# A change to a kernel

A Trainium2 kernel in raw Bass for eight cores. Each change is traced through the code before it is run; then its result is given, and at the end why.

## The inputs

From the reference program:

~~~python
kernel_name = 'mk_seq_postln_d1_jaxref_1024_0634b2'
def setup_inputs(seed: int = 0):
    np.random.seed(seed)
    _w = jnp.asarray
    def _L0_attn_setup():
        import jax, jax.numpy as jnp
        import numpy as np
        B, S, E, H, D = (2, 2048, 1024, 16, 64)
        key = jax.random.key(seed)
        ks = jax.random.split(key, 9)
        sc = 0.02
        return {'x': jax.random.normal(ks[0], (B, S, E), dtype=jnp.float32), 'Wq': jax.random.normal(ks[1], (H, E, D), dtype=jnp.float32) * sc, 'bq': jax.random.normal(ks[2], (H, D), dtype=jnp.float32) * sc, 'Wk': jax.random.normal(ks[3], (H, E, D), dtype=jnp.float32) * sc, 'bk': jax.random.normal(ks[4], (H, D), dtype=jnp.float32) * sc, 'Wv': jax.random.normal(ks[5], (H, E, D), dtype=jnp.float32) * sc, 'bv': jax.random.normal(ks[6], (H, D), dtype=jnp.float32) * sc, 'Wo': jax.random.normal(ks[7], (E, E), dtype=jnp.float32) * sc, 'bo': jax.random.normal(ks[8], (E,), dtype=jnp.float32) * sc}
    _L0_attn_in = _L0_attn_setup()
    def _L0_ffn_setup():
        import jax, jax.numpy as jnp
        import numpy as np
        DIM = 1024
        HIDDEN = 3072
        SCALE = 1.0 / 127.0
        def _dequant(w_int, dtype):
            return w_int.astype(dtype) * jnp.asarray(SCALE, dtype)
        key = jax.random.key(seed)
        k_x, k_g, k_u, k_d = jax.random.split(key, 4)
        x = jax.random.normal(k_x, (4, 2048, DIM), dtype=jnp.float32)
        w_gate = jax.random.randint(k_g, (HIDDEN, DIM), -127, 128, dtype=jnp.int32)
        w_up = jax.random.randint(k_u, (HIDDEN, DIM), -127, 128, dtype=jnp.int32)
        w_down = jax.random.randint(k_d, (DIM, HIDDEN), -127, 128, dtype=jnp.int32)
        return {'x': x, 'w_gate': w_gate, 'w_up': w_up, 'w_down': w_down}
    _L0_ffn_in = _L0_ffn_setup()
    _d = {
        "L0_attn_x": _L0_attn_in["x"],
        "L0_attn_Wq": _L0_attn_in["Wq"],
        "L0_attn_bq": _L0_attn_in["bq"],
        "L0_attn_Wk": _L0_attn_in["Wk"],
        "L0_attn_bk": _L0_attn_in["bk"],
        "L0_attn_Wv": _L0_attn_in["Wv"],
        "L0_attn_bv": _L0_attn_in["bv"],
        "L0_attn_Wo": _L0_attn_in["Wo"],
        "L0_attn_bo": _L0_attn_in["bo"],
        "L0_ffn_w_gate": _L0_ffn_in["w_gate"],
        "L0_ffn_w_up": _L0_ffn_in["w_up"],
        "L0_ffn_w_down": _L0_ffn_in["w_down"],
    }
    _x0 = _d["L0_attn_x"]
    _d["L0_attn_x"] = jax.random.normal(jax.random.fold_in(jax.random.key(seed), 1), (4, 4096, 1024), dtype=_x0.dtype)
    del _x0
    return _d
~~~

## The kernel

This version passes the check below. Parts that the changes do not touch are left out, as marked.

~~~python
import itertools
import numpy as np
import ml_dtypes
from contextlib import ExitStack
import concourse.bass as bass
import concourse.mybir as mybir
from concourse.bass_utils import run_bass_kernel_spmd
F32 = mybir.dt.float32
BF16 = mybir.dt.bfloat16
I32 = mybir.dt.int32
AF = mybir.ActivationFunctionType
ALU = mybir.AluOpType
SEQ, EMB, NHEAD, DHEAD, HID = 4096, 1024, 16, 64, 3072
NPAIR, NEC, NHC = 8, 8, 24
NTC = SEQ // 128
NQ = 2176
SCALE = 0.125
FS2 = 1.0 / (127.0 * 127.0)
EPS = 1e-5
NSLOT = 11
STEP = 2
LAG = 16
PROJECTED = 7
NROWS = 7
NOUT = 4
SBUF0 = 16512
KB = 1024
class Role:
    def __init__(self, rows, sets, parts, ny2):
        self.rows = rows
        self.n = sum(b - a for a, b in rows)
        self.keys = max(b for _, b in rows)
        self.chunks = self.keys // 128
        self.xblocks = [(k, min(512, self.keys - k)) for k in range(0, self.keys, 512)]
        self.blocks = []
        self.spans = []
        q0 = 0
        for a, b in rows:
            self.blocks += [(q0 + r - a, min(256, b - r), r // 128) for r in range(a, b, 256)]
            for a1, b1 in ((a, min(b, 1024)), (max(a, 1024), b)):
                self.spans += [(q0 + r - a, min(512, b1 - r)) for r in range(a1, b1, 512)]
            q0 += b - a
        self.sets = sets
        self.nset = sum(sets)
        self.parts = parts
        self.ny2 = ny2
    def key(self, q):
        for a, b in self.rows:
            if q < b - a:
                return a + q
            q -= b - a
ROLES = (Role(((768, 2944),), (9, 8), (384, 512), 3),
         Role(((0, 768), (2944, 4096)), (8, 7), (512, 448), 4))
class Plan:
    SCORES, PRODUCTS, CHANGE, EXP, MASK, EVICT, DIVIDE, STATS, NORM = 1, 0.28, 0.5, 4.72, 1.5, 3.5, 3.2, 3.6, 4
    LINK = 1.2
    def __init__(self, role):
        self.role = role
        self.quarters = []
        self.block_end = []
        for p in range(NPAIR):
            for b, (_, n, k0) in enumerate(role.blocks):
                for kc in range(k0 + n // 128):
                    for qt in range(max(kc - k0, 0), n // 128):
                        self.quarters.append((p, b, kc, qt))
                self.block_end.append(len(self.quarters) - 1)
        n = len(self.quarters)
        self.tiles = [range(h, min(h + 4, n)) for h in range(0, n, 4)]
        ends = sorted({t[-1] for t in self.tiles} | set(self.block_end))
        self.pv_count = {h: i + 1 for i, h in enumerate(ends)}
        self.steps = -(-len(self.tiles) // STEP)
        self.masked = {}
        self.for_scores = {}
        self.for_products = {}
        self.need = {}
        for h, (p, b, kc, qt) in enumerate(self.quarters):
            if self.diagonal(h):
                self.masked.setdefault(h // 4, len(self.masked))
            span = b if p == 0 else max(j for j, (q0, _) in enumerate(role.spans) if q0 <= role.blocks[b][0])
            for u in (('K', p, kc // 4), ('Q', p, span)):
                if u not in self.need:
                    self.for_scores.setdefault(h, []).append(u)
                    self.need[u] = h // (4 * STEP)
            u = ('V', p // 2, kc // 2)
            if u not in self.need:
                self.for_products.setdefault(h, []).append(u)
                self.need[u] = h // (4 * STEP) + 1
        self.units = []
        self.unit_no = {}
        self.first_of = set()
        self.bank = []
        self.before = []
# ... lines 93 to 97 left out
        self.pass_end = []
        q0 = 0
        for half, part in enumerate(role.parts):
            q1 = q0 + 128 * role.sets[half]
            parts = range(q0, q1, part)
            early = range(4) if half == 0 else range(0)
            for q in parts:
                self.waves += [(half * NHC + i, q, part) for i in early]
            for i in range(len(early), NHC):
                self.waves += [(half * NHC + i, q, part) for q in parts]
            self.pass_end.append(len(self.waves) - 1)
            q0 = q1
        first = self._first_units()
        for i, u in enumerate(first):
            self._unit(*u, bank=i % 3)
        self.nfirst = len(first)
        self._attention()
        self._network()
    def size(self, u):
        if u[0] == 'K':
            return self.role.xblocks[u[2]][1] // 64
        if u[0] == 'Q':
            return self.q_rows(u)[1] // 64
        if u[0] == 'V':
            return 4 * len(self.v_chunks(u))
        return dict(W=8, Y=24, T=2)[u[0]]
    def q_rows(self, u):
        return self.role.blocks[u[2]][:2] if u[1] == 0 else self.role.spans[u[2]]
    def v_chunks(self, u):
        return range(2 * u[2], min(2 * u[2] + 2, self.role.chunks))
    def diagonal(self, h):
        _, b, kc, qt = self.quarters[h]
        return kc == self.role.blocks[b][2] + qt
    def _first_units(self):
        if self.role is ROLES[0]:
            return [('K', 0, 0), ('V', 0, 0), ('V', 0, 1), ('K', 1, 0), ('K', 0, 1), ('Q', 0, 0), ('V', 0, 2),
                    ('V', 0, 3)]
        out = []
        for i in range(7):
            out += [('K', 0, i), ('V', 0, 2 * i), ('V', 0, 2 * i + 1)]
            if i == 0:
                out += [('K', 1, 0), ('Q', 0, 0), ('Q', 0, 1)]
            else:
                out += [('K', 1, i)]
            if i == 1:
                out += [('Q', 0, 2)]
        return out + [('Q', 0, 3)]
    def _attention(self):
        n, nb = len(self.tiles), len(self.role.blocks)
        shares = self._shares()
        norms = {}
# ... lines 149 to 154 left out
        def on_dve(when, long, what):
            nonlocal dve
            for x in sorted(x for x in later if x[0] <= when):
                later.remove(x)
                dve = max(dve, x[0]) + x[1]
                self.dve.append(x[2])
                if x[2][0] == 'M':
                    mask_end[x[2][1]] = dve + self.LINK
            if what:
                dve = max(dve, when) + long
                self.dve.append(what)
            return dve + self.LINK
        def seen(h):
            m = h // 4
            if not self.diagonal(h):
                return exp_end[m] + self.LINK
            if m not in mask_end:
                when, long, _ = next(x for x in later if x[2] == ('M', m))
                return max(dve, when) + long + self.LINK
            return mask_end[m]
        for g in range(self.steps):
            here = range(STEP * g, min(STEP * g + STEP, n))
            begin = max(clock, exp_end.get(STEP * g - 3, 0))
            for m in here:
                clock = max(clock, exp_end.get(m - 3, 0)) + self.SCORES
                act = exp_end[m] = max(act, clock) + self.EXP
                self.pe.append(('S', m))
                self.act.append(('X', m))
                if m in self.masked:
                    later.append((act + self.LINK, self.MASK * sum(self.diagonal(h) for h in self.tiles[m]),
                                  ('M', m)))
            for qt in norms.get(g - 1, ()):
                self.act.append(('R', qt))
                later.append((act + 4, self.NORM, ('N', qt)))
            clock += self.CHANGE
            for m in range(max(STEP * g - STEP, 0), STEP * g):
                ready += self.tiles[m]
            queue = list(shares.get(g, ()))
            while queue or ready and (clock < begin + STEP * self.EXP or len(ready) > LAG):
                on_dve(clock, 0, None)
                may_u = queue and (queue[0][1] > 0 or clock >= bank_free)
                p_time = 0
                if ready:
                    p_time = seen(ready[0])
                    if self._first(ready[0]):
                        p_time = max(p_time, o_free)
                may_p = ready and clock >= p_time
                border = any(self._first(h) for h in ready[1:])
                if not may_u and not may_p:
                    if not queue and self._first(ready[0]) and g < self.steps - 1:
                        break
                    clock = min(([bank_free] if queue else []) + ([p_time] if ready else []))
                elif may_u and not (may_p and border):
                    u, first, last = queue.pop(0)
                    if first == 0:
                        self._new(*u)
                        done = self.quarters[ready[0]] if ready else self.quarters[4 * STEP * g]
                        assert u[0] != 'V' or done[0] >= 2 * u[1] - 2, u
                        assert u[0] != 'W' or ('P', self.block_end[nb * 7 + u[1] // 2]) in self.pe, u
                    no = self.unit_no[u]
                    self.pe.append(('U', (no, first, last)))
                    clock += last - first
                    if last == self.size(u):
                        bank_free = on_dve(clock + self.LINK, self.EVICT, ('E', no))
                        if u[0] == 'W':
                            later.append((dve + 0.1, self.STATS, ('A', no)))
                        if u[0] == 'W' and u[2] == 1:
                            norms.setdefault(g, []).append(u[1])
                else:
                    h = ready.pop(0)
                    block = self._products(h)
                    clock += self.PRODUCTS
                    if block is not None:
                        o_free = on_dve(clock + self.LINK, self.DIVIDE, ('D', block))
            clock += self.CHANGE
        self.late_p = ready + [h for m in here for h in self.tiles[m]]
        on_dve(max([x[0] for x in later], default=0), 0, None)
        done = {what for what in self.dve if what[0] == 'N'}
        self.late = [qt for g in sorted(norms) for qt in norms[g] if ('N', qt) not in done]
    def _first(self, h):
        return self.quarters[h][2:] == (0, 0)
    def _products(self, h):
        self.pe.append(('P', h))
        if h not in self.block_end:
            return None
        return self.block_end.index(h)
    def _shares(self):
        out = {}
        nb = len(self.role.blocks)
        def last_step(p):
            return self.block_end[nb * p + nb - 1] // (4 * STEP)
        units = []
        for u, need in self.need.items():
            if u in self.unit_no:
                continue
            kind, a, i = u
            first = 0
            if kind in 'KQ' and a >= 2:
                first = last_step(a - 2)
            elif kind == 'V' and a >= 2:
                first = last_step(2 * a - 3) + 5
            units.append((first, need, u))
        begin = last_step(NPAIR - 2) + PROJECTED
        units = [(first, min(need, begin), u) for first, need, u in units]
        self._spread(out, sorted(units, key=lambda x: x[1]), range(begin))
        rows = []
        for qt in range(NROWS):
            first = self.block_end[nb * (NPAIR - 1) + qt // 2] // (4 * STEP) + 6
            rows += [(first, self.steps, ('W', qt, 0)), (first, self.steps, ('W', qt, 1))]
            if qt:
                rows.append((first, self.steps, ('T', qt - 1)))
        self._spread(out, rows, range(begin, self.steps))
        return out
    def _spread(self, out, units, steps):
        units = list(units)
        flow = [self.size(u) for _, _, u in units]
        left = 0
        needs = [need for _, need, _ in units]
        now, done = None, 0
        for g in steps:
            here = out[g] = []
            total, rate = 0, 0.0
            for need, size in zip(needs, flow):
                total += size
                rate = max(rate, total / max(need - g, 1))
            left += rate
            for k, size in enumerate(flow):
                part = min(size, rate)
                flow[k] -= part
                rate -= part
            while now or units:
                must = (now or units[0])[1] <= g + 1
                if not now:
                    may = [x for x in units if x[0] <= g]
                    if not may or left < 2 and not must:
                        break
                    now = may[0]
                    units.remove(now)
                size = self.size(now[2])
                share = size - done if must or left >= size - done - 2.5 or size < 8 else 4
                here.append((now[2], done, done + share))
                done += share
                left -= share
                if done < size:
                    break
                assert g < now[1], (g, now)
                now, done = None, 0
                if left < 8 and not (units and units[0][1] <= g + 1):
                    break
        assert not units and not now
    def _waves(self, *ws):
        for w in ws:
            self.pe.append(('G', w))
            self.act.append(('G', w))
            self.dve.append(('H', w))
    def _network(self):
        role = self.role
        ring = itertools.cycle((4, 3, 0))
        def unit(*u):
            self._unit(*u, bank=next(ring))
# ... lines 315 to 321 left out
        for qt in self.late:
# ... lines 323 to 325 left out
        w = 0
        for qt in range(NROWS, role.nset):
            if qt > NROWS:
                unit('W', qt, 0)
# ... lines 330 to 334 left out
            w += 1
        unit('T', role.nset - 2)
        self.dve.append(('N', role.nset - 1))
        self._waves(w, w + 1, w + 2)
        unit('T', role.nset - 1)
        w += 3
        q0 = 0
        for half in range(2):
            self._waves(*range(w, self.pass_end[half] + 1))
            w = self.pass_end[half] + 1
            for qt in range(q0, q0 + role.sets[half]):
                unit('Y', qt, 0)
                if qt > q0:
                    self.dve.append(('N', role.nset + qt - 1))
                unit('Y', qt, 1)
                self.act.append(('R', role.nset + qt))
            if half == 0:
                self._waves(w)
                w += 1
            self.dve.append(('N', role.nset + qt))
            q0 += role.sets[half]
    def _new(self, *unit, bank=0):
        no = self.unit_no[unit] = len(self.units)
        if unit[:2] not in {u[:2] for u in self.units}:
            self.first_of.add(unit)
        self.units.append(unit)
        self.bank.append(bank)
        self.before.append(self.last_in[bank])
        self.last_in[bank] = no
        return no
    def _unit(self, *unit, bank=0):
        u = self._new(*unit, bank=bank)
        self.pe.append(('U', (u, 0, self.size(unit))))
        self.dve.append(('E', u))
        if unit[0] in 'WY':
            self.dve.append(('A', u))
    def done(self, *unit):
        return self.unit_no[unit] + 1
    def all_done(self, kind, a):
        return max(no for no, u in enumerate(self.units) if u[:2] == (kind, a)) + 1
def build():
    nc = bass.Bass("TRN2", target_bir_lowering=False)
    es = ExitStack()
    d = {}
    for name, shape, dt in [
        ('x', (8, 128, NEC, 512), F32), ('xq', (NQ, EMB), F32),
        ('wq', (NPAIR, 128, NEC, 128), F32), ('wk', (NPAIR, 128, NEC, 128), F32),
        ('wv', (4, 128, NEC, 256), F32), ('wo', (128, NPAIR, EMB), F32),
        ('bq', (128, NPAIR), F32), ('bk', (128, NPAIR), F32),
        ('bo', (128, EMB), F32), ('bv', (128, 4, 256), F32),
        ('wg', (NHC, 128, NEC, 128), I32), ('wu', (NHC, 128, NEC, 128), I32),
        ('wd', (128, NHC, EMB), I32),
        ('mk', (128, 128), BF16), ('ident', (128, 128), BF16), ('role', (1, 1), I32),
    ]:
        d[name] = nc.dram_tensor(name, list(shape), dt, kind="ExternalInput").ap()
    y = nc.dram_tensor('y', [NQ, EMB], F32, kind="ExternalOutput").ap()
    es.enter_context(nc.sbuf_tensor('arena', [128, 207 * KB], mybir.dt.uint8))
    ps_s = [es.enter_context(nc.psum_tensor(f'ps_s{i}', [128, 2, 512], F32)) for i in range(3)]
    ps_u = es.enter_context(nc.psum_tensor('ps_u', [128, 512], F32))
    bank_o = es.enter_context(nc.psum_tensor('bank_o', [128, 512], F32))
    ps_o = bank_o[:, 0:260].rearrange("p (q h f) -> p q h f", q=2, h=2)
    unit_banks = [ps_u[:], ps_s[2][:, 0, :], ps_s[2][:, 1, :], ps_s[0][:, 0, :], ps_s[0][:, 1, :]]
    def sem(name):
        return es.enter_context(nc.semaphore(name))
# ... lines 399 to 432 left out
    def place(name, kb, shape, dt):
        return nc.alloc_sbuf_tensor_at(name, list(shape), dt, offset=SBUF0 + int(kb * KB))
    wgb = place('wgb', 80, [128, 4, NEC, 128], BF16)
    wub = place('wub', 88, [128, 4, NEC, 128], BF16)
    V2 = place('V2', 96, [128, 2, NTC, 4, 65], BF16)
    wo_sb = place('wo_sb', 96, [128, NPAIR, EMB], BF16)
    x01 = place('x01', 80, [128, NEC, 1024], BF16)
    wq_sb = place('wq_sb', 152.5, [128, 2, NEC, 128], BF16)
    wk_sb = place('wk_sb', 156.5, [128, 2, NEC, 128], BF16)
    wv_sb = place('wv_sb', 160.5, [128, 2, NEC, 256], BF16)
    xq_sb = [place(f'xq_sb{i}', kb, [128, EMB], F32)
             for i, kb in enumerate((160.5, 164.5, 191.5, 195.5, 199.5, 64, 68, 72, 76, 52, 56, 60))]
    PT = place('PT', 168.5, [128, NSLOT, 2, 512], BF16)
    o_nat = place('o_nat', 203.5, [128, NOUT, 2, 128], BF16)
    gs = place('gs', 203.5, [128, 2, 512], BF16)
    ident = place('ident_sb', 206, [128, 128], BF16)
    mask_sb = place('mask_sb', 206.25, [128, 128], BF16)
    bv_sb = place('bv_sb', 199.5, [128, 4, 256], F32)
    rec = place('rec', 206.5, [128, 2, 2, 2], F32)
    bq_sb = place('bq_sb', 206.6875, [128, NPAIR], F32)
    bk_sb = place('bk_sb', 206.71875, [128, NPAIR], F32)
    eps_sb = place('eps_sb', 206.75, [128, 1], F32)
    st = place('st', 206.78125, [128, 2, 2, 6], F32)
    mv = place('mv', 206.875, [128, 2, 2], F32)
    ln_sb = place('ln_sb', 206.90625, [128, 2, 1], F32)
    rs = place('rs', 206.9375, [128, 2, 1], F32)
    consts = [('bq', bq_sb), ('bk', bk_sb), ('mk', mask_sb), ('ident', ident)]
    def programs(r):
        role = ROLES[r]
        plan = Plan(role)
        nq, ny2, nblock = role.n, role.ny2, len(role.blocks)
        ntile = len(plan.tiles)
        rows_pass = 128 * max(role.sets)
        def place(name, kb, shape, dt):
            return nc.alloc_sbuf_tensor_at(f'{name}_{r}', list(shape), dt, offset=SBUF0 + int(kb * KB))
        o_allT = place('o_allT', 0, [128, NPAIR, nq], BF16)
        x1T = place('x1T', 0, [128, NEC, nq], BF16)
        x2 = place('x2', (34, 32)[r], [128, NEC, role.keys - 1024], BF16)
        x1 = place('x1', (34, 32)[r], [128, role.nset, EMB], BF16)
        y2 = place('y2', (68, 64)[r], [128, ny2, EMB], F32)
        y1 = place('y1', (124, 129)[r], [128, 2, (1280, EMB)[r]], F32)[:, :, 0:EMB]
        hT = place('hT', 96, [128, NHC, rows_pass], BF16)
        K2T = place('K2T', 129, [128, 2, role.keys], BF16)
        Q2T = place('Q2T', (140.5, 145)[r], [128, 2, nq], BF16)
        wd_sb = place('wd_sb', (150, 144)[r], [128, NHC, EMB], BF16)
        def xT(ec, k, n):
            return x01[:, ec, k:k + n] if k + n <= 1024 else x2[:, ec, k - 1024:k + n - 1024]
        def hslot(hc):
            return (hc + 8) % NHC
        def pass_row(q):
            return q if q < 128 * role.sets[0] else q - 128 * role.sets[0]
        def xq_slot(qt):
            return qt if qt < 12 else qt - 8
        def block_rows(b):
            return b // nblock, *role.blocks[b % nblock][:2]
        def ot_count(b):
            return 16 * (b // NOUT + 1)
        def sync_program(sp):
            for b in range(NPAIR * nblock):
                sp.wait_ge(sem_o, b + 1)
                p, q, n = block_rows(b)
                sp.dma_start(o_allT[:, p, q:q + n].rearrange("p (q k) -> p q k", k=128),
                             o_nat[:, b % NOUT, 0:n // 128].rearrange("p q f -> p (q f)"),
                             transpose=True).then_inc(sem_ot[b % NOUT], 16)
            last = role.nset - 1
            for j in range(last):
                sp.wait_ge(sem_n, role.nset + j + 1)
                sp.dma_start(y[j * 128:(j + 1) * 128], y2[:, j % ny2]).then_inc(sem_y[j % ny2], 16)
            sp.wait_ge(sem_n, role.nset + last + 1)
            sp.dma_start(y[last * 128:(last + 1) * 128, 0:512], y2[:, last % ny2, 0:512]).then_inc(sem_last[0], 16)
            for i in range(ny2):
                sp.wait_ge(sem_y[i], 16 * len(range(i, last, ny2)))
        def gpsimd_program(pool):
            def load_qk(p):
                if p >= 2:
                    pool.wait_ge(sem_unit, plan.all_done('K', p - 2))
                    pool.wait_ge(sem_unit, plan.all_done('Q', p - 2))
                pool.dma_start(wk_sb[:, p % 2], d['wk'][p]).then_inc(sem_wk[p % 2], 16)
                pool.dma_start(wq_sb[:, p % 2], d['wq'][p]).then_inc(sem_wq[p % 2], 16)
            def load_v(g):
                if g >= 2:
                    pool.wait_ge(sem_unit, plan.all_done('V', g - 2))
                pool.dma_start(wv_sb[:, g % 2], d['wv'][g]).then_inc(sem_wv[g % 2], 16)
            def load_x(b):
                k, n = role.xblocks[b]
                pool.dma_start(x2[:, :, k - 1024:k + n - 1024], d['x'][b][:, :, 0:n]).then_inc(sem_xin[b], 16)
            def load_bo(qt):
                pool.dma_start(xq_sb[xq_slot(qt)][:], d['bo']).then_inc(sem_bo[xq_slot(qt)], 16)
            def add_rows(qt):
                slot = xq_slot(qt)
                pool.wait_ge(sem_bo[slot], 16 * (qt // 12 + 1))
                pool.dma_start(xq_sb[slot][:], d['xq'][qt * 128:(qt + 1) * 128],
                               accum_op=ALU.add).then_inc(sem_xq[slot], 16)
            def load_gu(i):
                if i >= 4:
                    pool.wait_ge(sem_u, max(w for w, x in enumerate(plan.waves) if x[0] == i - 4) + 1)
                hc = i % NHC
                pool.dma_start(wgb[:, i % 4], d['wg'][hc]).then_inc(sem_wgu[i % 4], 16)
                pool.dma_start(wub[:, i % 4], d['wu'][hc]).then_inc(sem_wgu[i % 4], 16)
# ... lines 532 to 534 left out
            for a in range(2):
                pool.memset(V2[:, a, :, :, 64:65], 1.0).then_inc(sem_preset, 1)
            for b in range(3, len(role.xblocks)):
                load_x(b)
            if r == 0:
# ... lines 540 to 545 left out
            load_v(3)
            for p in range(4, NPAIR):
                load_qk(p)
            pool.wait_ge(sem_pv, plan.pv_count[plan.block_end[nblock * 6 - 1]])
            pool.dma_start(wo_sb[:], d['wo']).then_inc(sem_wo, 16)
            pool.wait_ge(sem_ev, plan.all_done('V', 3))
# ... lines 552 to 561 left out
            for qt in range(5, 12):
                add_rows(qt)
            for qt in range(12, role.nset):
                pool.wait_ge(sem_ev, plan.done('W', xq_slot(qt), 1))
                load_bo(qt)
                add_rows(qt)
            def load_wd(c):
                pool.dma_start(wd_sb[:, 4 * c:4 * c + 4], d['wd'][:, 4 * c:4 * c + 4]).then_inc(sem_wd, 16)
            pool.wait_ge(sem_pv, len(plan.pv_count))
            for c in range(3):
                load_wd(c)
            load_gu(4)
            for c in range(3, 6):
                load_wd(c)
                load_gu(2 + c)
            for i in range(8, 2 * NHC):
                load_gu(i)
        def tensor_program(pe):
            def busy(n):
                for _ in range(n):
                    pe.matmul(ps_s[0][:, 0, :], PT[:, 0, 0, 0:128], PT[:, 0, 0, :], start=True, stop=True)
            seen_exp = seen_ev = seen_o = seen_ot = 0
            def project(unit, ps, first, last):
                kind, a, i = unit
                size = plan.size(unit)
                if kind == 'K':
                    if first == 0:
                        if unit in plan.first_of:
                            pe.wait_ge(sem_wk[a % 2], 16 * (a // 2 + 1))
# ... lines 591 to 594 left out
                    k, n = role.xblocks[i]
                    for ec in range(NEC * first // size, NEC * last // size):
                        if a == 0 and i == 0 and ec % 2 == 0:
                            if ec:
                                busy(5)
                            pe.wait_ge(sem_x0[ec // 2], 16)
                        inst = pe.matmul(ps[:, 0:n], wk_sb[:, a % 2, ec, :], xT(ec, k, n),
                                         start=(ec == 0), stop=(ec == NEC - 1))
                elif kind == 'Q':
                    q0, n = plan.q_rows(unit)
                    k = role.key(q0)
                    if first == 0:
                        if unit in plan.first_of:
                            pe.wait_ge(sem_wq[a % 2], 16 * (a // 2 + 1))
                        if a == 0 and k + n > 512:
                            pe.wait_ge(sem_xin[(k + n - 1) // 512], 16)
                    for ec in range(NEC * first // size, NEC * last // size):
                        inst = pe.matmul(ps[:, 0:n], wq_sb[:, a % 2, ec, :], xT(ec, k, n),
                                         start=(ec == 0), stop=(ec == NEC - 1))
                else:
                    if first == 0 and unit in plan.first_of:
                        if a == 0:
                            busy(8)
                        pe.wait_ge(sem_wv[a % 2], 16 * (a // 2 + 1))
                    for j in range(2 * first, 2 * last):
                        h, ec = j // NEC, j % NEC
                        c = 2 * i + h
                        inst = pe.matmul(ps[:, h * 256:(h + 1) * 256],
                                         xT(ec, c * 128, 128),
                                         wv_sb[:, a % 2, ec, :],
                                         start=(ec == 0), stop=(ec == NEC - 1))
                return inst
            def rows_out(unit, ps, first, last):
                nonlocal seen_ot
                _, qt, half = unit
                if unit == ('W', 0, 0):
                    pe.wait_ge(sem_wo, 16)
                b = nblock * 7 + qt // 2
                if b >= seen_ot:
                    seen_ot = b + 1
                    if qt == 0:
                        for i in range(b - NOUT + 1, b):
                            pe.wait_ge(sem_ot[i % NOUT], ot_count(i))
                    pe.wait_ge(sem_ot[b % NOUT], ot_count(b))
                for hdc in range(first, last):
                    inst = pe.matmul(ps, o_allT[:, hdc, qt * 128:(qt + 1) * 128],
                                     wo_sb[:, hdc, half * 512:(half + 1) * 512],
                                     start=(hdc == 0), stop=(hdc == NPAIR - 1))
                return inst
            def transposed(qt, ps):
                pe.wait_ge(sem_n, qt + 1)
                out = ps.bitcast(BF16).rearrange("p (e k) -> p e k", k=128)
                for ec in range(NEC):
                    inst = pe.transpose(out[:, ec, :], x1[:, qt, ec * 128:(ec + 1) * 128], ident[:])
                return inst
            def down(unit, ps):
                _, qt, half = unit
                if qt == 0 and half == 0:
                    pe.wait_ge(sem_wd, 16 * 6)
                if half == 0:
                    last = max(w for w, (i, q, n) in enumerate(plan.waves)
                               if q <= 128 * qt + 127 < q + n and i % NHC == NHC - 1)
                    pe.wait_ge(sem_h, last + 1)
                q = pass_row(128 * qt)
                for hc in range(NHC):
                    inst = pe.matmul(ps, hT[:, hslot(hc), q:q + 128],
                                     wd_sb[:, hc, half * 512:(half + 1) * 512],
                                     start=(hc == 0), stop=(hc == NHC - 1))
                return inst
            def scores(m):
                nonlocal seen_exp, seen_ev
                if m - 2 > seen_exp:
                    seen_exp = m - 2
                    pe.wait_ge(sem_exp, m - 2)
# ... lines 669 to 672 left out
                while h <= plan.tiles[m][-1]:
                    p, b, kc, qt = plan.quarters[h]
                    n = 2 if h < plan.tiles[m][-1] and plan.quarters[h + 1][:3] == (p, b, kc) else 1
                    for k in range(n):
                        for u in plan.for_scores.get(h + k, ()):
                            if plan.done(*u) > seen_ev:
                                seen_ev = plan.done(*u)
                                pe.wait_ge(sem_ev, plan.done(*u))
                    c, q = 128 * (h % 4), role.blocks[b][0] + 128 * qt
                    for i in range(2):
                        rows = slice(64 * i, 64 * i + 64)
                        inst = pe.matmul(ps_s[m % 3][:, i, c:c + 128 * n],
                                         K2T[rows, p % 2, kc * 128:(kc + 1) * 128],
                                         Q2T[rows, p % 2, q:q + 128 * n],
                                         start=True, stop=True, tile_position=(64 * i, 0))
                    h += n
                inst.then_inc(sem_s, 1)
            def products(h):
# ... lines 691 to 693 left out
                if h == 0:
                    pe.wait_ge(sem_preset, 3)
                if kc == 0 and qt == 0 and nblock * p + b > seen_o:
                    seen_o = nblock * p + b
                    pe.wait_ge(sem_o, nblock * p + b)
                for u in plan.for_products.get(h, ()):
                    if plan.done(*u) > seen_ev:
                        seen_ev = plan.done(*u)
                        pe.wait_ge(sem_ev, plan.done(*u))
                if plan.diagonal(h):
                    if not any(plan.diagonal(k) for k in range(4 * m, h)):
                        seen_exp = max(seen_exp, m + 1)
                        pe.wait_ge(sem_mask, plan.masked[m] + 1)
                elif m + 1 > seen_exp:
# ... lines 708 to 717 left out
            def wave(w):
                nonlocal seen_ev
                i, q, n = plan.waves[w]
                hc = i % NHC
                if w == 0:
                    pe.wait_ge(sem_exp, ntile)
                if w == min(k for k, x in enumerate(plan.waves) if x[0] == i):
                    pe.wait_ge(sem_wgu[i % 4], 32 * (i // 4 + 1))
                if hc == 0 and plan.done('T', (q + n - 1) // 128) > seen_ev:
# ... lines 727 to 740 left out
            for what, no in plan.pe:
                if what == 'U':
                    no, first, last = no
                    unit, ps = plan.units[no], unit_banks[plan.bank[no]]
                    if first == 0 and plan.before[no] is not None and plan.before[no] + 1 > seen_ev:
                        seen_ev = plan.before[no] + 1
                        pe.wait_ge(sem_ev, seen_ev)
                    if first == 0 and plan.bank[no] >= 3 and (ntile - 1) // 3 * 3 + 1 > seen_exp:
                        seen_exp = (ntile - 1) // 3 * 3 + 1
                        pe.wait_ge(sem_exp, seen_exp)
                    if unit[0] == 'W':
                        inst = rows_out(unit, ps, first, last)
                    elif unit[0] == 'T':
                        inst = transposed(unit[1], ps)
                    elif unit[0] == 'Y':
                        inst = down(unit, ps)
                    else:
                        inst = project(unit, ps, first, last)
                    if last == plan.size(unit):
                        inst.then_inc(sem_unit, 1)
                elif what == 'S':
                    scores(no)
                elif what == 'P':
                    products(no)
                else:
                    wave(no)
        def scalar_program(act):
            act.wait_ge(sem_preset, 3)
            for what, no in plan.act:
# ... lines 770 to 775 left out
                elif what == 'R':
# ... lines 777 to 780 left out
                    act.activation(rs[:, no % 2], ln_sb[:, no % 2], AF.Exp,
                                   scale=-0.5).then_inc(sem_rs, 1)
                else:
                    if no < 2:
                        for b in range(NPAIR * nblock - NOUT, NPAIR * nblock):
                            if b % NOUT // 2 == no:
                                act.wait_ge(sem_ot[b % NOUT], ot_count(b))
# ... lines 788 to 791 left out
                    act.activation(gs[:, no % 2, 0:n], ps_s[1 + no % 2][:, 0, 0:n], AF.Silu,
                                   scale=1.0 / 127.0).then_inc(sem_silu, 1)
            last = role.nset - 1
            act.wait_ge(sem_n, 2 * role.nset + 1)
            act.dma_start(y[last * 128:(last + 1) * 128, 512:EMB], y2[:, last % ny2, 512:EMB]).then_inc(sem_last[1], 16)
        def vector_program(dve):
            def project(unit, ps):
# ... lines 799 to 803 left out
                elif kind == 'Q':
                    q, n = plan.q_rows(unit)
                    dve.tensor_scalar(Q2T[:, a % 2, q:q + n], ps[:, 0:n],
                                      bq_sb[:, a:a + 1], None, ALU.add).then_inc(sem_ev, 1)
                else:
                    c = plan.v_chunks(unit)
                    if a < 2 and unit in plan.first_of:
                        dve.wait_ge(sem_bv[a], 16)
                    dve.tensor_add(V2[:, a % 2, c[0]:c[-1] + 1, :, 0:64],
                                   ps[:, 0:256 * len(c)].rearrange("p (c h f) -> p c h f", h=4, f=64),
                                   bv_sb[:, a].rearrange("p (h f) -> p h f", f=64).unsqueeze(1)
                                   .broadcast_to([128, len(c), 4, 64])).then_inc(sem_ev, 1)
            def normalised(b):
                dve.wait_ge(sem_pv, plan.pv_count[plan.block_end[b]])
                n = block_rows(b)[2] // 128
                dve.reciprocal(rec[:, b % 2, 0:n], ps_o[:, 0:n, :, 64]).then_inc(sem_rec, 1)
                if b >= NOUT:
                    dve.wait_ge(sem_ot[b % NOUT], ot_count(b - NOUT))
                dve.wait_ge(sem_rec, b + 1)
                dve.tensor_mul(o_nat[:, b % NOUT, 0:n].rearrange("p q (h f) -> p q h f", f=64),
                               ps_o[:, 0:n, :, 0:64],
                               rec[:, b % 2, 0:n].unsqueeze(3).broadcast_to([128, n, 2, 64])).then_inc(sem_o, 1)
            def statistics(row, half, norm):
                dve.bn_stats(st[:, norm % 2, half, :], row).then_inc(sem_bn, 1)
                if half == 1:
                    dve.wait_ge(sem_bn, 2 * norm + 2)
                    dve.bn_aggr(mv[:, norm % 2, :], st[:, norm % 2]).then_inc(sem_mv, 1)
            def rows_out(unit, ps, no):
                _, qt, half = unit
                cols = slice(half * 512, (half + 1) * 512)
                if half == 0:
                    dve.wait_ge(sem_xq[xq_slot(qt)], 16 * (qt // 12 + 1))
                    if qt >= 2:
                        dve.wait_ge(sem_n, qt - 1)
                dve.tensor_add(y1[:, qt % 2, cols], ps, xq_sb[xq_slot(qt)][:, cols]).then_inc(sem_ev, 1)
            def down(unit, ps, no):
                _, qt, half = unit
                cols = slice(half * 512, (half + 1) * 512)
                if half == 0 and qt >= ny2:
                    dve.wait_ge(sem_y[qt % ny2], 16 * (qt // ny2))
                dve.scalar_tensor_tensor(y2[:, qt % ny2, cols], ps, FS2, x1[:, qt, cols],
                                         ALU.mult, ALU.add).then_inc(sem_ev, 1)
            dve.wait_ge(sem_const, 16 * len(consts))
            for what, no in plan.dve:
                if what == 'E':
# ... lines 849 to 857 left out
                    elif unit[0] == 'Y':
                        down(unit, ps, no)
                    else:
                        project(unit, ps)
                elif what == 'A':
# ... lines 863 to 865 left out
                    if kind == 'W':
                        statistics(y1[:, qt % 2, cols], half, qt)
                    else:
                        statistics(y2[:, qt % ny2, cols], half, role.nset + qt)
                elif what == 'M':
                    dve.wait_ge(sem_exp, no + 1)
# ... lines 872 to 879 left out
                elif what == 'N':
                    dve.wait_ge(sem_rs, no + 1)
                    if no < role.nset:
                        src, dst = y1[:, no % 2], x1[:, no]
                    else:
                        src = dst = y2[:, (no - role.nset) % ny2]
                    for cols in ((slice(0, EMB),) if no < 2 * role.nset - 1 else (slice(0, 512), slice(512, EMB))):
                        dve.tensor_scalar(dst[:, cols], src[:, cols], mv[:, no % 2, 0:1], rs[:, no % 2],
                                          ALU.subtract, ALU.mult).then_inc(sem_n, 1)
                else:
                    i, q, n = plan.waves[no]
                    dve.wait_ge(sem_u, no + 1)
# ... lines 892 to 894 left out
                    q = pass_row(q)
                    dve.tensor_mul(hT[:, hslot(i % NHC), q:q + n], ps_s[1 + no % 2][:, 1, 0:n],
                                   gs[:, no % 2, 0:n]).then_inc(sem_h, 1)
        return sync_program, gpsimd_program, tensor_program, scalar_program, vector_program
# ... lines 899 to 901 left out
        def _(sp):
            for name, dst in consts:
                sp.dma_start(dst[:], d[name]).then_inc(sem_const, 16)
            sp.dma_start(bv_sb[:, 0], d['bv'][:, 0]).then_inc(sem_bv[0], 16)
            role = sp.alloc_register('role_sp')
            sp.reg_load(role, d['role'][0:1, 0:1])
            with sp.If_eq(role, 1):
                roles[1][0](sp)
            with sp.Else():
                roles[0][0](sp)
            for i in range(2):
                sp.wait_ge(sem_last[i], 16)
# ... lines 914 to 931 left out
        def _(pe):
            role = pe.alloc_register('role_pe')
            pe.reg_load(role, d['role'][0:1, 0:1])
            pe.wait_ge(sem_zero, 1)
            for _ in range(24):
                pe.matmul(ps_s[0][:, 0, :], PT[:, 0, 0, 0:128], PT[:, 0, 0, :], start=True, stop=True)
            with pe.If_eq(role, 1):
                roles[1][2](pe)
            with pe.Else():
                roles[0][2](pe)
        @block.scalar
        def _(act):
            role = act.alloc_register('role_act')
            act.reg_load(role, d['role'][0:1, 0:1])
            with act.If_eq(role, 1):
                roles[1][3](act)
            with act.Else():
                roles[0][3](act)
        @block.vector
        def _(dve):
            role = dve.alloc_register('role_dve')
            dve.reg_load(role, d['role'][0:1, 0:1])
            dve.memset(PT[:, 0, 0, :], 0.0).then_inc(sem_zero, 1)
            with dve.If_eq(role, 1):
                roles[1][4](dve)
            with dve.Else():
                roles[0][4](dve)
    es.close()
    return nc
def _prep_shared(inp):
# ... lines 962 to 973 left out
    def qk_tiles(W):
        fm = np.ascontiguousarray(np.transpose(W, (1, 0, 2)).reshape(EMB, EMB))
        out = np.empty((NPAIR, 128, NEC, 128), np.float32)
        for p in range(NPAIR):
            blk = fm[:, 128 * p:128 * (p + 1)]
            out[p] = blk.reshape(NEC, 128, 128).transpose(1, 0, 2)
        return np.ascontiguousarray(out)
# ... lines 981 to 1000 left out
def own_rows(r):
    return np.concatenate([np.arange(a, b) for a, b in ROLES[r].rows])
# ... lines 1003 to 1025 left out
~~~

## The check

Each version is built for the chip and then run in the instruction-level simulator with its race detector on. The run must end, and the outputs must be finite and agree with the reference within bounds. A version can fail by a data race, a semaphore race, a deadlock, NaN or inf, wrong values, a read of memory that it has not written, or a refusal by the build. The simulator fills memory that was never written with NaN and refuses most reads of bytes that still belong to an earlier tile.

## Change 1, to the kernel above

~~~diff
--- before.py
+++ after.py
@@ -13,7 +13,7 @@
 SEQ, EMB, NHEAD, DHEAD, HID = 4096, 1024, 16, 64, 3072
 NPAIR, NEC, NHC = 8, 8, 24
 NTC = SEQ // 128
-NQ = 2176
+NQ = 2304
 SCALE = 0.125
 FS2 = 1.0 / (127.0 * 127.0)
 EPS = 1e-5
@@ -36,21 +36,23 @@
         self.spans = []
         q0 = 0
         for a, b in rows:
-            self.blocks += [(q0 + r - a, min(256, b - r), r // 128) for r in range(a, b, 256)]
             for a1, b1 in ((a, min(b, 1024)), (max(a, 1024), b)):
+                self.blocks += [(q0 + r - a, min(256, b1 - r), r // 128) for r in range(a1, b1, 256)]
                 self.spans += [(q0 + r - a, min(512, b1 - r)) for r in range(a1, b1, 512)]
             q0 += b - a
         self.sets = sets
         self.nset = sum(sets)
         self.parts = parts
         self.ny2 = ny2
+    def block_of(self, qt):
+        return max(j for j, (q, _, _) in enumerate(self.blocks) if q <= 128 * qt)
     def key(self, q):
         for a, b in self.rows:
             if q < b - a:
                 return a + q
             q -= b - a
-ROLES = (Role(((768, 2944),), (9, 8), (384, 512), 3),
-         Role(((0, 768), (2944, 4096)), (8, 7), (512, 448), 4))
+ROLES = (Role(((384, 2688),), (9, 9), (384, 384), 2),
+         Role(((0, 384), (2688, 4096)), (7, 7), (448, 448), 4))
 class Plan:
     SCORES, PRODUCTS, CHANGE, EXP, MASK, EVICT, DIVIDE, STATS, NORM = 1, 0.28, 0.5, 4.72, 1.5, 3.5, 3.2, 3.6, 4
     LINK = 1.2
@@ -210,7 +212,7 @@
                         self._new(*u)
                         done = self.quarters[ready[0]] if ready else self.quarters[4 * STEP * g]
                         assert u[0] != 'V' or done[0] >= 2 * u[1] - 2, u
-                        assert u[0] != 'W' or ('P', self.block_end[nb * 7 + u[1] // 2]) in self.pe, u
+                        assert u[0] != 'W' or ('P', self.block_end[nb * 7 + self.role.block_of(u[1])]) in self.pe, u
                     no = self.unit_no[u]
                     self.pe.append(('U', (no, first, last)))
                     clock += last - first
@@ -240,7 +242,7 @@
         return self.block_end.index(h)
     def _shares(self):
         out = {}
-        nb = len(self.role.blocks)
+        role, nb = self.role, len(self.role.blocks)
         def last_step(p):
             return self.block_end[nb * p + nb - 1] // (4 * STEP)
         units = []
@@ -259,7 +261,7 @@
         self._spread(out, sorted(units, key=lambda x: x[1]), range(begin))
         rows = []
         for qt in range(NROWS):
-            first = self.block_end[nb * (NPAIR - 1) + qt // 2] // (4 * STEP) + 6
+            first = self.block_end[nb * (NPAIR - 1) + role.block_of(qt)] // (4 * STEP) + 6
             rows += [(first, self.steps, ('W', qt, 0)), (first, self.steps, ('W', qt, 1))]
             if qt:
                 rows.append((first, self.steps, ('T', qt - 1)))
@@ -467,13 +469,13 @@
             return nc.alloc_sbuf_tensor_at(f'{name}_{r}', list(shape), dt, offset=SBUF0 + int(kb * KB))
         o_allT = place('o_allT', 0, [128, NPAIR, nq], BF16)
         x1T = place('x1T', 0, [128, NEC, nq], BF16)
-        x2 = place('x2', (34, 32)[r], [128, NEC, role.keys - 1024], BF16)
-        x1 = place('x1', (34, 32)[r], [128, role.nset, EMB], BF16)
-        y2 = place('y2', (68, 64)[r], [128, ny2, EMB], F32)
+        x2 = place('x2', (36, 32)[r], [128, NEC, role.keys - 1024], BF16)
+        x1 = place('x1', (36, 32)[r], [128, role.nset, EMB], BF16)
+        y2 = place('y2', (72, 64)[r], [128, ny2, EMB], F32)
         y1 = place('y1', (124, 129)[r], [128, 2, (1280, EMB)[r]], F32)[:, :, 0:EMB]
         hT = place('hT', 96, [128, NHC, rows_pass], BF16)
         K2T = place('K2T', 129, [128, 2, role.keys], BF16)
-        Q2T = place('Q2T', (140.5, 145)[r], [128, 2, nq], BF16)
+        Q2T = place('Q2T', (140, 145)[r], [128, 2, nq], BF16)
         wd_sb = place('wd_sb', (150, 144)[r], [128, NHC, EMB], BF16)
         def xT(ec, k, n):
             return x01[:, ec, k:k + n] if k + n <= 1024 else x2[:, ec, k - 1024:k + n - 1024]
@@ -482,7 +484,7 @@
         def pass_row(q):
             return q if q < 128 * role.sets[0] else q - 128 * role.sets[0]
         def xq_slot(qt):
-            return qt if qt < 12 else qt - 8
+            return qt if qt < 12 else qt - 9
         def block_rows(b):
             return b // nblock, *role.blocks[b % nblock][:2]
         def ot_count(b):
@@ -629,7 +631,7 @@
                 _, qt, half = unit
                 if unit == ('W', 0, 0):
                     pe.wait_ge(sem_wo, 16)
-                b = nblock * 7 + qt // 2
+                b = nblock * 7 + role.block_of(qt)
                 if b >= seen_ot:
                     seen_ot = b + 1
                     if qt == 0:
~~~

### Trace

1. The diff, hunk by hunk.
   - `NQ` goes from 2176 to 2304: the rows of `xq` and `y`.
   - `blocks` is now cut at key 1024; `block_of` is new; `ROLES` gets new rows, sets, parts and `ny2`.
   - The `W` assert, the first step in `_shares` and `rows_out` on PE use `block_of(qt)` for `qt // 2`.
   - Role 0 moves `x2`, `x1`, `y2` and `Q2T`. `hT` is placed as before, but its stride `rows_pass` follows `sets`.
   - `xq_slot` becomes `qt - 9` from row 12.

2. Shapes. Role 0 has 384..2688, n = 2304 = 18·128, and 1152/384 = 3 parts in each pass. Role 1 has 384 + 1408 = 1792 = 14·128, and 896/448 = 2 parts in each pass. `NQ` = 2304 covers the larger role.

3. Blocks. Role 0 gets 256, 256, 128 up to key 1024, then six of 256 and one of 128, so 10 blocks. Role 1 gets 256, 128, then five of 256 and one of 128, so 8. For role 1's second row the part below 1024 is `range(2688, 1024, 256)`, which is empty. Because of the cut at 1024, no pair-0 Q unit straddles `x01` and `x2`: role 0's third block is keys 896..1024. `block_of(4)` in role 0 is 2 (block start 512) and `block_of(5)` is 3 (start 640), so `sem_ot` is waited for on the right block. A Q unit of 128 rows has size 2, and `NEC * first // size` gives all eight chunks.

4. Role 0 placement, in KB. `o_allT` is 8·2304·2 B = 36, so it fills 0..36. `x2` is 8·1664·2 B = 26, at 36..62. `x1` is 18·2 = 36, at 36..72. `y2` is 8, at 72..80, up to `wgb`. `K2T` is 10.5, at 129..139.5; `Q2T` is 9, at 140..149; `wd_sb` starts at 150. These close without a clash among simultaneous tenants.

5. Does an `x1` row overwrite an `xq_sb` slot still to be read in role 0? Row 8 is now at 52..54, the first half of slot 9 (52..56). `W 9` half 0 reads exactly columns 0..511 of it, and half 1 reads 54..56. The loop starts with `unit('W', qt, 0)`, and the last row's `N` follows the loop, which fits `N 8` coming after that half-0 eviction; the line placing it (330-334) is left out. Row 9 at 54..56 comes after `W 9` is complete. Rows 14 and 15 lie in slot 5 (64..68), used by row 14; rows 16 and 17 lie in slot 6, used by row 15. No certain fault here.

6. Slot reuse. Row 12 takes slot 3 and waits for `plan.done('W', 3, 1)`; row 17 takes slot 8. In role 0 `wd_sb` chunk 5 is 190..198 and covers part of slot 3 (195.5..199.5). `load_wd(5)` follows `load_gu(6)`, which waits for the last wave of i = 2. With three parts that is wave 10, counted to the iteration of row 17, well after row 12. This closes by the `sem_u` count and the schedule around it.

7. `hT` stride. `hT = place('hT', 96, [128, NHC, rows_pass], BF16)` has `rows_pass = 128 * max(role.sets)`. In role 0 sets stay at 9 for the maximum: 2304 B per hidden chunk, and `hslot(0)` = 8 gives 96 + 18 = 114. In role 1 the maximum falls from 8 to 7: 896·2 = 1792 B = 1.75 KB.

8. Where does role 1's first hidden chunk land? `hslot(0)` = 8, so its offset is 96 + 8·1.75 = 110, ending at 111.75. Chunk 1 is slot 9 at 111.75..113.5. The other tenant is `wo_sb = place('wo_sb', 96, [128, NPAIR, EMB], BF16)`: 8·1024·2 B = 16 KB, at 96..112. Its pair 7 is at 110..112. Before the change the stride was 2 KB and slot 8 began at 112, exactly behind `wo_sb`. Now `hT[:, 8]` lies wholly on `wo_sb[:, 7]`, and slot 9 begins on its last 256 bytes.

9. Is `wo_sb` still read when that slot is written? `_network` sets `w = 0`, then runs `for qt in range(NROWS, role.nset)`, rows 7..13 in role 1, with `w += 1` in each trip and `_waves(w, w + 1, w + 2)` only afterwards. The call inside the loop is among the left-out lines, but `w` starting at 0 and continuing after the loop leaves waves 0..6 to be issued there; otherwise they would never run. Wave 0 thus belongs to trip 7, and rows 8..13 are projected after that trip. Each runs `for hdc in range(first, last)` with first 0 and last 8, so hdc 7 reads `wo_sb[:, 7, half * 512:...]`.

10. The write. `_waves` appends `('H', 0)` to DVE, which executes `tensor_mul(hT[:, hslot(0), 0:448], ...)`: bytes 110 KB to 110.875 KB on 128 partitions, that is, columns 0..447 of pair 7 in `wo_sb`. Wave 4, in trip 11, writes the same slot at 448..896, columns 448..895, touching both halves. Wave 1 writes slot 9, the last 128 columns.

11. What orders `H 0` against `W 8` half 0 on PE? `H` waits for `sem_u`, which only places it behind earlier PE work. The Trainium skill's page on TensorE says matmuls complete in program order, so the reads of rows up to 7 are before it. PE's own wait for `W 8` is the bank wait `plan.before[no] + 1`; `sem_ot` for its block was waited for at row 7. With the three-bank ring, that names an eviction three units back, from around row 7; such an eviction need not follow `H 0` in the DVE list. `H 0` must also wait for ACT's Silu, while PE goes on. No printed wait makes the `W 8` matmul wait for `sem_h` ≥ 1. Its read and the DVE write of the same SBUF bytes are therefore unordered.

12. Could hidden lines supply an order? A `wave` may wait for `sem_h` of an earlier wave to reuse a bank, but that orders later waves, and then the later `W` rows would read overwritten weights: wrong values instead. Either way role 1 is damaged, since nothing reloads `wo_sb`.

13. Other overlaps of role 1's `hT`, briefly: `y1` at 129..137 meets slots 18 and up, hidden chunks 10 to 15; the waves through the end of the projections are 0..9, i at most 4, slot 12 ending at 118.75. In role 0 wave 13 writes 123.75..124.5, onto `y1[0]`, whose last row is 16, and `N 17` already precedes it on DVE.

14. Weighing: the blocks, slots and role 0 layout hold on the printed lines. The fault is role 1's shrunken `hT` stride, which pulls slot 8 back onto `wo_sb` pair 7 while rows 8..13 still need it. The first meeting is the DVE write of wave 0 beside the PE read for row 8, with no semaphore between, so a data race is the forecast; wrong values are the second possibility should the left-out waits order them.

Verdict before the run: it fails with a data race (chance of passing: 4 in 100).

### Result

The version read memory that it had not written, or went out of bounds.

~~~text
RuntimeError: Attempt to read data for sbuf tensor wo_sb_46 (id: 10) accessed memory that's potentially conflicting with
  - hT_1_93 (line 469, 
~~~

## Trying a fix

Steps 8 to 10 found it: the message's `wo_sb_46` is the output weight, and `hT_1_93` is role 1's `hT`, whose slot 8 now starts at 110 KB. The message is cut after `line 469`. A repair can restore the 2 KB slot stride; role 0's is unchanged.

~~~diff
--- before.py
+++ after.py
@@ -465,5 +465,5 @@
         nq, ny2, nblock = role.n, role.ny2, len(role.blocks)
         ntile = len(plan.tiles)
-        rows_pass = 128 * max(role.sets)
+        rows_pass = 128 * max(8, *role.sets)
         def place(name, kb, shape, dt):
             return nc.alloc_sbuf_tensor_at(f'{name}_{r}', list(shape), dt, offset=SBUF0 + int(kb * KB))
~~~

Role 1's slot 8 returns to 112 KB, directly behind `wo_sb`. Its `hT` spans 96..144 KB and ends where `wd_sb` starts. Waves 0..9 reach only slot 12, ending at 122 KB, below `y1` at 129. Role 0 keeps 2304 bytes per slot. The remaining risk is a second fault hidden by the first, such as row 8 of `x1` on slot 9 in role 0, whose order rests partly on left-out lines. Chance of passing: 83 in 100.

The patched version passed the check.

The run confirms that role 1's wider `hT` slots pass the check; the patched version was not run on a chip. It cures the fault: slot 8 starts at 112 KB, where `wo_sb` ends, and no wait is added. It gives up the smaller role 1 buffer, 48 KB for 42. A first slot of 10 in role 1's `hslot` would also clear `wo_sb`, at 113.5 KB (not run). The pass shows no second fault.

## Why change 1 failed

The deciding rule is the check's refusal to read bytes that belong to another tile; the overlap comes from the code. Before the change, eight sets in role 1's first pass kept the first slot used clear of the output weight. A chip would be harmed too: no printed line reloads `wo_sb`, so any later row would multiply by overwritten weights (not run).

The trace in hindsight. Steps 7 to 10 hold; that wave 0 belongs to trip 7 is inferred around left-out lines, and the message names the two buffers but not the wave or the row. The error is in step 14: "with no semaphore between, so a data race is the forecast". It weighed only race against wrong values. The printed check says that the simulator "refuses most reads of bytes that still belong to an earlier tile"; two differently named allocations share these bytes, and rows up to 13 read after waves have written. By that rule such a read is refused even when it is ordered, so step 12's "wrong values instead" was false for this check as well.

Step 11 also claimed more than the print carries: the order around `wave` and the eviction of rows is partly left out, so the absence of an order was not shown. Step 13 speaks of waves 0..9 before the projections end; the last row's projection is likely issued in the trip of wave 6, ahead of the three waves after the loop, which leaves its conclusion standing.

To carry over. When a change shrinks a stride of a buffer that overlays another and is filled from a middle slot, recompute that slot's start against the other tenant's end. Most stale reads across two named allocations are refused as such by this simulator, even when they are ordered.
